# Schedule of the second layer norm within the software pipeline: weight groups ahead of the token groups, slots for the inverse-root steps and the normalise calls

A Trainium2 kernel in raw Bass, reviewed for correctness before it was run.

## The reference

~~~python
import numpy as np
import jax
import jax.numpy as jnp
def _softmax(x, axis=-1):
    return jax.nn.softmax(x, axis=axis)
def _gelu(x):
    return jax.nn.gelu(x, approximate=True)
def _silu(x):
    return jax.nn.silu(x)
def _sigmoid(x):
    return jax.nn.sigmoid(x)
def _layernorm(x, axis=-1, eps=1e-05):
    m = jnp.mean(x, axis=axis, keepdims=True)
    v = jnp.var(x, axis=axis, keepdims=True)
    return (x - m) / jnp.sqrt(v + eps)
def _scatter_add(tgt, idx, src, axis=0):
    return tgt.at[idx].add(src)
def _segment_sum(src, seg, n):
    return jax.ops.segment_sum(src, seg, n)
kernel_name = 'mk_flamingo_gated_d1_seqx_r8_660eb1'
def setup_inputs(seed: int=0):
    np.random.seed(seed)
    _w = jnp.asarray
    def _rec_inputs():
        import jax
        import jax.numpy as jnp
        _rk = jax.random.key(seed)
        x = -0.000125 + 0.9999 * jax.random.normal(jax.random.fold_in(_rk, 1), (2, 256, 512), jnp.float32)
        _lenS = 256 - jax.random.randint(jax.random.fold_in(_rk, 7), (2,), 0, max(1, 256 // 4) + 1, jnp.int32)
        _lenS2 = 512 - jax.random.randint(jax.random.fold_in(_rk, 8), (2,), 0, max(1, 512 // 4) + 1, jnp.int32)
        _ctx_4096P = jax.random.normal(jax.random.fold_in(_rk, 11), (2, 16, 512), jnp.float32)
        _ctx_4096c = jax.random.dirichlet(jax.random.fold_in(_rk, 511), 0.3 * jnp.ones((16,), jnp.float32), (2, 512))
        _ctx_4096t = jnp.einsum('bsk,bkd->bsd', _ctx_4096c, _ctx_4096P)
        _ctx_4096t = _ctx_4096t * jax.lax.rsqrt(jnp.mean(jnp.square(_ctx_4096t)) + 1e-12) * 0.953939
        ctx_4096 = -5.72187e-05 + 0.999849 * (_ctx_4096t + 0.3 * jax.random.normal(jax.random.fold_in(_rk, 611), (2, 512, 512), jnp.float32))
        _g = jax.random.normal(jax.random.fold_in(_rk, 9001), (2, 1), jnp.float32)
        _g = jnp.sign(_g) * jnp.maximum(jnp.abs(_g), 1.0) + (_g == 0) * 1.0
        g_xattn = _g[0]
        g_ffn = _g[1]
        return (x, ctx_4096, g_xattn, g_ffn)
    x, ctx_4096, g_xattn, g_ffn = _rec_inputs()
    def _L0_xattn_setup():
        import jax, jax.numpy as jnp
        import numpy as np
        QMIN = 0.0
        QMAX = 255.0
        def fake_quant(x, scale, zp):
            s = scale.reshape(())
            z = zp.reshape(())
            q = jnp.clip(jnp.round(x / s + z), QMIN, QMAX)
            return (q - z) * s
        key = jax.random.key(seed)
        k1, k2 = jax.random.split(key)
        B, M, K, N = (4, 256, 512, 512)
        x1 = jax.random.normal(k1, (B, M, K), dtype=jnp.float32)
        x2 = jax.random.normal(k2, (B, K, N), dtype=jnp.float32)
        x1_scale = jnp.full((1,), 8.0 / 255.0, dtype=jnp.float32)
        x1_zp = jnp.full((1,), 128.0, dtype=jnp.float32)
        x2_scale = jnp.full((1,), 8.0 / 255.0, dtype=jnp.float32)
        x2_zp = jnp.full((1,), 128.0, dtype=jnp.float32)
        return {'x1': x1, 'x2': x2, 'x1_scale': x1_scale, 'x1_zp': x1_zp, 'x2_scale': x2_scale, 'x2_zp': x2_zp}
    _L0_xattn_all = _L0_xattn_setup()
    _L0_xattn_in = {k: v for k, v in _L0_xattn_all.items() if k in ('x1_scale', 'x1_zp', 'x2_scale', 'x2_zp')}
    del _L0_xattn_all
    def _L0_ffn_setup():
        import jax, jax.numpy as jnp
        import numpy as np
        FP8_MAX = 448.0
        CHUNK = 128
        def _quant_dequant_fp8(x):
            M, K = x.shape
            C = K // CHUNK
            xr = x.reshape(M, C, CHUNK)
            amax = jnp.max(jnp.abs(xr), axis=-1, keepdims=True)
            scale = jnp.maximum(amax, 0.0001) / FP8_MAX
            q = (xr / scale).astype(jnp.float8_e4m3fn)
            deq = q.astype(jnp.float32) * scale
            return deq.reshape(M, K)
        key = jax.random.key(seed)
        k0, k1, k2, k3, k4 = jax.random.split(key, 5)
        B, L, H, I = (2, 512, 512, 1792)
        X0 = jax.random.normal(k0, (B, L, H), dtype=jnp.float32)
        W0 = (jax.random.normal(k1, (I, H), dtype=jnp.float32) * 0.02).astype(jnp.bfloat16)
        bias0 = (jax.random.normal(k2, (I,), dtype=jnp.float32) * 0.02).astype(jnp.bfloat16)
        W1 = (jax.random.normal(k3, (H, I), dtype=jnp.float32) * 0.02).astype(jnp.bfloat16)
        bias1 = (jax.random.normal(k4, (H,), dtype=jnp.float32) * 0.02).astype(jnp.bfloat16)
        return {'X0': X0, 'W0': W0, 'bias0': bias0, 'W1': W1, 'bias1': bias1}
    _L0_ffn_all = _L0_ffn_setup()
    _L0_ffn_in = {k: v for k, v in _L0_ffn_all.items() if k in ('W0', 'bias0', 'W1', 'bias1')}
    del _L0_ffn_all
    return {'x': x, 'ctx_4096': ctx_4096, 'g_xattn': g_xattn, 'g_ffn': g_ffn, 'L0_xattn_x1_scale': _L0_xattn_in['x1_scale'], 'L0_xattn_x1_zp': _L0_xattn_in['x1_zp'], 'L0_xattn_x2_scale': _L0_xattn_in['x2_scale'], 'L0_xattn_x2_zp': _L0_xattn_in['x2_zp'], 'L0_ffn_W0': _L0_ffn_in['W0'], 'L0_ffn_bias0': _L0_ffn_in['bias0'], 'L0_ffn_W1': _L0_ffn_in['W1'], 'L0_ffn_bias1': _L0_ffn_in['bias1']}
def reference(x, ctx_4096, g_xattn, g_ffn, L0_xattn_x1_scale, L0_xattn_x1_zp, L0_xattn_x2_scale, L0_xattn_x2_zp, L0_ffn_W0, L0_ffn_bias0, L0_ffn_W1, L0_ffn_bias1):
    import jax
    import jax.numpy as jnp
    def _L0_xattn_ref(x1, x2, x1_scale, x1_zp, x2_scale, x2_zp):
        import jax, jax.numpy as jnp
        import numpy as np
        QMIN = 0.0
        QMAX = 255.0
        def fake_quant(x, scale, zp):
            s = scale.reshape(())
            z = zp.reshape(())
            q = jnp.clip(jnp.round(x / s + z), QMIN, QMAX)
            return (q - z) * s
        q1 = fake_quant(x1, x1_scale, x1_zp)
        q2 = fake_quant(x2, x2_scale, x2_zp)
        return jnp.matmul(q1, q2)
    def _L0_ffn_ref(X0, W0, bias0, W1, bias1):
        import jax, jax.numpy as jnp
        import numpy as np
        FP8_MAX = 448.0
        CHUNK = 128
        def _quant_dequant_fp8(x):
            M, K = x.shape
            C = K // CHUNK
            xr = x.reshape(M, C, CHUNK)
            amax = jnp.max(jnp.abs(xr), axis=-1, keepdims=True)
            scale = jnp.maximum(amax, 0.0001) / FP8_MAX
            q = (xr / scale).astype(jnp.float8_e4m3fn)
            deq = q.astype(jnp.float32) * scale
            return deq.reshape(M, K)
        B, L, H = X0.shape
        compute_dtype = W0.dtype
        X = X0.astype(compute_dtype).astype(jnp.float32).reshape(-1, H)
        W0d = _quant_dequant_fp8(W0.astype(jnp.float32))
        W1d = _quant_dequant_fp8(W1.astype(jnp.float32))
        Xd = _quant_dequant_fp8(X)
        D = Xd @ W0d.T + bias0.astype(jnp.float32)
        D = jax.nn.gelu(D, approximate=False)
        D = D.astype(compute_dtype).astype(jnp.float32)
        Dd = _quant_dequant_fp8(D)
        E = Dd @ W1d.T + bias1.astype(jnp.float32)
        return E.astype(compute_dtype).reshape(B, L, H)
    x = x + jnp.tanh(g_xattn[0]) * _L0_xattn_ref(_layernorm(x, axis=-1), ctx_4096, L0_xattn_x1_scale, L0_xattn_x1_zp, L0_xattn_x2_scale, L0_xattn_x2_zp)
    x = x + jnp.tanh(g_ffn[0]) * _L0_ffn_ref(_layernorm(x, axis=-1), L0_ffn_W0, L0_ffn_bias0, L0_ffn_W1, L0_ffn_bias1)
    return x
_drawn_inputs = setup_inputs
def setup_inputs(seed=0):
    import zlib
    import numpy as np
    out = dict(_drawn_inputs(seed))
    spreads = {}
    factors = {'L0_ffn_W0': 4.362, 'L0_ffn_bias0': 8.0, 'L0_ffn_W1': 4.159, 'L0_ffn_bias1': 48.32}
    for name, (base, spread) in spreads.items():
        noise = np.random.default_rng([zlib.crc32(name.encode()), seed]).standard_normal(out[name].shape)
        drawn = base * np.exp(spread * noise) if base else spread * noise
        out[name] = jnp.asarray(drawn.astype(out[name].dtype))
    for name, factor in factors.items():
        out[name] = (out[name] * factor).astype(out[name].dtype)
    return out
~~~

## The kernel before

This version deadlocked:

~~~text
DeadlockException: Deadlock detected!
simulate(): machine quiescent with 10 timeline(s) still parked — deadlock:
  core 0 I-138: parked on SemWait { wait: SyncWait { sync_type: semaphore, id: 134, ant_name: Some("amax_ready"), wait_mode: sem_ge_imm, wait_value: Some(11), wait_reg: None }, receive_overhead_ns: 8 }
  core 0 I-1438: parked on SemWait { wait: SyncWait { sync_type: semaphore, id: 139, ant_name: Some("t_ready"), wait_mode: sem_ge_imm, wait_value: Some(17), wait_reg: None }, receive_overhead_ns: 12 }
  core 0 I-500: parked on SemWait { wait: SyncWait { sync_type: semaphore, id: 133, ant_name: Some("xb_ready"), wait_mode: sem_ge_imm, wait_value: Some(4), wait_reg: None }, receive_overhead_ns: 7 }
  core 0 I-502: parked on DeviceAcquire { device: Engine { engine: DVE, component: WAIT_STAGE }, role: OTHER, parts: DeviceParts { mask: 65535, mode: 0 } }
  core 0 I-504: parked on DeviceAcquire { device: Engine { engine: DVE, component: WAIT_STAGE }, role: OTHER, parts: DeviceParts { mask: 65535, mode: 0 } }
  core 0 I-506: parked on DeviceAcquire { device: Engine { engine: DVE, component: WAIT_STAGE }, role: OTHER, parts: DeviceParts { mask: 65535, mode: 0 } }
  core 0 I-508: parked on DeviceAcquire { device: Engine { engine: DVE, component: WAIT_STAGE }, role: OTHER, parts: DeviceParts { mask: 65535, mode: 0 } }
[cut]
~~~

~~~python
from contextlib import ExitStack
import concourse.bass as bass
from concourse import mybir
ALU = mybir.AluOpType
ACT = mybir.ActivationFunctionType
AX = mybir.AxisListType
F32 = mybir.dt.float32
F32R = mybir.dt.float32r
BF16 = mybir.dt.bfloat16
U16 = mybir.dt.uint16
U8 = mybir.dt.uint8
I32 = mybir.dt.int32
P = 128
FP8_MAX = 448.0
AMAX_FLOOR = 1e-4
LN_EPS = 1e-5
ROOT_MAGIC = 0x5F3759DF
ROOT_STEPS = 12
UNIT = 4
BUFS = 4
YBUFS = 3
DIAGS = 6
W1_BEFORE_X = 2
SHARES = [0, 0, 0, 0, 0, 3, 3, 3, 3, 3, 3, 3, 3, 3, 3, 3, 3, 3, 3, 3, 3, 3, 3, 3, 3]
def plan(HC, IC, TT):
    half = (IC + 1) // 2 // UNIT * UNIT + (UNIT if (IC + 1) // 2 % UNIT else 0)
    parts = [(0, half), (half, IC - half)]
    w0 = [("w0", k, 0, 2 * HC) for k in range(IC // 2)]
    xg = [("x", k, 0, 2 * HC) for k in range(TT // 2)]
    w1 = [("w1", h, c, n) for h in range(HC) for c, n in parts]
    dg = [("d", i, c, n) for i in range(TT) for c, n in parts]
    groups = w0 + w1[:W1_BEFORE_X] + xg + w1[W1_BEFORE_X:] + dg
    units = []
    for kind, k, c0, n in groups:
        if kind in ("w0", "x"):
            units.append([(kind, 2 * k + r, 0, HC) for r in range(2)])
        else:
            units.append([(kind, k, c, min(UNIT, c0 + n - c)) for c in range(c0, c0 + n, UNIT)])
    return groups, units
def gated_ffn(nc, x, ctx_in, g_xattn, g_ffn, s1, z1, s2, z2, W0, bias0, W1, bias1, out):
    B, S, H = x.shape
    K = ctx_in.shape[1]
    I = W0.shape[0]
    TOK = B * S
    TT = TOK // P
    TB = S // P
    HC = H // P
    IC = I // P
    KC = K // P
    assert K == H and KC == UNIT and HC == UNIT and IC % 2 == 0 and TT % 2 == 0
    groups, units = plan(HC, IC, TT)
    G = len(groups)
    first_unit = [sum(len(u) for u in units[:g]) for g in range(G + 1)]
    X0 = next(g for g in range(G) if groups[g][0] == "x")
    D0 = next(g for g in range(G) if groups[g][0] == "d")
    XEND = X0 + TT // 2
    QW = 2 * UNIT
    INV = 1.0 / (FP8_MAX * FP8_MAX)
    COLS = [(c, min(UNIT, IC - c)) for c in range(0, IC, UNIT)]
    JOBS = [(i, c, w) for i in range(TT) for c, w in COLS]
    slots = list(range(XEND, D0))
    jobs_at = {g: [n for n in range(len(JOBS)) if n * len(slots) // len(JOBS) == g - XEND] for g in slots}
    ATT_AT = {2 + i: i for i in range(TT)}
    X1_AT = {4 + i: i for i in range(TT)}
    ROOT_AT = {4 + 1: (0, 0), 4 + 2: (0, 7), 4 + 3: (2, 0), 4 + 4: (2, 7)}
    NORM_AT = {5 + i: i for i in range(TT)}
    MOVE_AT = {n: n for n in range(TT)}
    CTX_AT = {0 + n: n for n in range(2 * B)}
    assert 4 + TT - 1 <= X0 + TT // 2 - 3
    ACT_CHUNKS = [SHARES[g] for g in range(G)]
    with ExitStack() as ctx:
        def sb(name, shape, dt):
            return ctx.enter_context(nc.sbuf_tensor(name, shape, dt))
        def sem(name):
            return ctx.enter_context(nc.semaphore(name))
        xs = sb("xs", [P, TT, H], F32)
        cs = sb("cs", [P, B, KC, H], F32)
        w0s = sb("w0s", [P, IC, H], BF16)
        w1s = sb("w1s", [P, HC, I], BF16)
        b0s = sb("b0s", [1, I], BF16)
        b1s = sb("b1s", [1, H], BF16)
        prow = sb("prow", [1, 6], F32)
        ones = sb("ones", [1, P], F32)
        ident = sb("ident", [P, P], F32)
        scale_row = sb("scale_row", [1, P], BF16)
        pc = sb("pc", [P, 6], F32)
        S1, Z1, S2, Z2, GX, GF = [pc[:, n:n + 1] for n in range(6)]
        rs = sb("rs", [P, 2], F32)
        nz = sb("nz", [P, 2], F32)
        th = sb("th", [P, 2], F32)
        ss12 = sb("ss12", [P, 1], F32)
        att_gain = sb("att_gain", [P, 1], F32)
        stats = sb("stats", [P, TT, nc.vector.BN_STATS_DIM], F32)
        mv = sb("mv", [P, TT, nc.vector.BN_AGGR_DIM], F32)
        ve = sb("ve", [P, TT], F32)
        vh = sb("vh", [P, TT], F32)
        rr = sb("rr", [P, TT], F32)
        rstd = sb("rstd", [P, TT], F32)
        nmr = sb("nmr", [P, TT], F32)
        qx_scale = sb("qx_scale", [P, TT], F32)
        qx_mean = sb("qx_mean", [P, TT], F32)
        qx_bias = sb("qx_bias", [P, TT], F32)
        ln = sb("ln", [P, TT, H], F32)
        lq = sb("lq", [P, TT, H], U8)
        cq = sb("cq", [P, B, KC, H], U8)
        q1t = sb("q1t", [P, KC, TOK], F32)
        xb = sb("xb", [P, TT, H], BF16)
        am = sb("am", [P, BUFS, QW], F32)
        amf = sb("amf", [P, BUFS, QW], F32)
        qr = sb("qr", [P, BUFS, QW], F32)
        yy = sb("yy", [P, YBUFS, QW * P], F32)
        mag = sb("mag", [P, BUFS, QW * P], BF16)
        tt = sb("tt", [P, BUFS, QW * P], BF16)
        diag = sb("diag", [P, DIAGS, UNIT, P], BF16)
        w0t = sb("w0t", [P, HC, I], F32R)
        xt = sb("xt", [P, HC, TOK], F32R)
        w1t = sb("w1t", [P, IC, H], F32R)
        dt_ = sb("dt_", [P, 2, IC, P], F32R)
        dact = w0s[:, :, :].rearrange("p t h -> p (t h)")[:, 0:TT * I].rearrange("p (i n) -> p i n", i=TT)
        assert TT * I <= IC * H
        eb = sb("eb", [P, 2, H], BF16)
        tbank = ctx.enter_context(nc.psum_tensor("tbank", [P, 2, 512], F32))
        abank = ctx.enter_context(nc.psum_tensor("abank", [P, 2, 512], F32))
        fbank = ctx.enter_context(nc.psum_tensor("fbank", [P, 2, 512], F32))
        ebank = ctx.enter_context(nc.psum_tensor("ebank", [P, 2, 512], F32))
        FBANKS = [fbank[:, 0, :], fbank[:, 1, :], abank[:, 0, :], abank[:, 1, :]]
        x_in = [sem(f"x_in{b}") for b in range(B)]
        ctx_sem = [sem(f"ctx_sem{b}") for b in range(B)]
        w0_in = [sem(f"w0_in{n}") for n in range(IC // 2)]
        w1_in = [sem(f"w1_in{h}") for h in range(HC)]
        bias_in = sem("bias_in")
        par_in = sem("par_in")
        const_ready = sem("const_ready")
        ident_step = sem("ident_step")
        par_bc = sem("par_bc")
        par_ready = sem("par_ready")
        tanh_ready = sem("tanh_ready")
        dve_step = sem("dve_step")
        qx_ready = sem("qx_ready")
        norm_ready = sem("norm_ready")
        lq_step = sem("lq_step")
        fq_ready = sem("fq_ready")
        cq_step = sem("cq_step")
        cq_ready = sem("cq_ready")
        q1_tr = sem("q1_tr")
        q1_ready = sem("q1_ready")
        att_done = sem("att_done")
        x1_ready = sem("x1_ready")
        xb_ready = sem("xb_ready")
        amax_ready = sem("amax_ready")
        scale_ready = sem("scale_ready")
        y_dve = sem("y_dve")
        y_act = sem("y_act")
        exp_ready = sem("exp_ready")
        t_ready = sem("t_ready")
        diag_ready = sem("diag_ready")
        tr_done = sem("tr_done")
        op_ready = sem("op_ready")
        f1_done = sem("f1_done")
        d_ready = sem("d_ready")
        f2_done = sem("f2_done")
        e_ready = sem("e_ready")
        res_ready = sem("res_ready")
        out_sem = sem("out_sem")
        x_d = x.rearrange("b (t p) h -> p (b t) h", p=P)
        ctx_d = ctx_in.rearrange("b (c p) n -> p b c n", p=P)
        w0_d = W0.rearrange("(t p) h -> p t h", p=P)
        w1_d = W1.rearrange("(t p) i -> p t i", p=P)
        out_d = out.rearrange("b (t p) h -> p (b t) h", p=P)
        def source(g):
            kind, k, c0, n = groups[g]
            if kind == "w0":
                return w0s[:, 2 * k:2 * k + 2, :].rearrange("p t h -> p (t h)")
            if kind == "x":
                return xb[:, 2 * k:2 * k + 2, :].rearrange("p t h -> p (t h)")
            return (w1s if kind == "w1" else dact)[:, k, c0 * P:(c0 + n) * P]
        def acts(g):
            return sum(n > 0 for n in ACT_CHUNKS[:g + 1])
        def wait_y_free(eng, g):
            if g >= YBUFS:
                eng.wait_ge(t_ready, first_unit[g - YBUFS + 1])
        def wait_mag_free(eng, g):
            if g >= BUFS:
                eng.wait_ge(tr_done, first_unit[g - BUFS + 1])
        block = ctx.enter_context(nc.Block())
        @block.sync
        def _(sp):
            sp.dma_start(w0s[:, 0:2, :], w0_d[:, 0:2, :]).then_inc(w0_in[0], 16)
            for b in range(B):
                sp.dma_start(xs[:, b * TB:(b + 1) * TB, :], x_d[:, b * TB:(b + 1) * TB, :]).then_inc(x_in[b], 16)
            for n, v in enumerate((s1, z1, s2, z2, g_xattn, g_ffn)):
                sp.dma_start(prow[:, n:n + 1], v.rearrange("(a n) -> a n", a=1)).then_inc(par_in, 16)
            for n in range(1, IC // 2):
                sp.dma_start(w0s[:, 2 * n:2 * n + 2, :], w0_d[:, 2 * n:2 * n + 2, :]).then_inc(w0_in[n], 16)
                if n <= B:
                    sp.dma_start(cs[:, n - 1], ctx_d[:, n - 1]).then_inc(ctx_sem[n - 1], 16)
            for h in range(HC):
                sp.dma_start(w1s[:, h, :], w1_d[:, h, :]).then_inc(w1_in[h], 16)
            sp.dma_start(b0s[:, :], bias0.rearrange("(a n) -> a n", a=1)).then_inc(bias_in, 16)
            sp.dma_start(b1s[:, :], bias1.rearrange("(a n) -> a n", a=1)).then_inc(bias_in, 16)
            for i in range(TT):
                sp.wait_ge(res_ready, i + 1)
                sp.dma_start(out_d[:, i, :], xs[:, i, :]).then_inc(out_sem, 16)
            sp.wait_ge(out_sem, 16 * TT)
        @block.gpsimd
        def _(pool):
            pool.memset(ones[:, :], 1.0).then_inc(const_ready, 1)
            pool.memset(scale_row[:, :], FP8_MAX * FP8_MAX).then_inc(const_ready, 1)
            pool.memset(ident[:, :], 0.0).then_inc(ident_step, 1)
            pool.wait_ge(ident_step, 1)
            pool.affine_select(out=ident[:, :], in_=ident[:, :], compare_op=ALU.not_equal, fill=1.0, base=0,
                               pattern=[[-1, P]], channel_multiplier=1).then_inc(const_ready, 1)
            def diagonals(g):
                pool.wait_ge(amax_ready, g + 1)
                c = 0
                for j, (_, _, _, w) in enumerate(units[g]):
                    u = first_unit[g] + j
                    if u >= DIAGS:
                        pool.wait_ge(tr_done, u - DIAGS + 1)
                    src = amf[:, g % BUFS, c:c + w].unsqueeze(2).broadcast_to((P, w, P))
                    pool.affine_select(out=diag[:, u % DIAGS, 0:w, :], in_=src, compare_op=ALU.is_equal, fill=0.0,
                                       base=0, pattern=[[0, w], [-1, P]], channel_multiplier=1).then_inc(diag_ready, 1)
                    c += w
            for g in range(G):
                diagonals(g)
        @block.vector
        def _(dve):
            steps = [0]
            def mark(ins):
                steps[0] += 1
                ins.then_inc(dve_step, 1)
                return steps[0]
            def chain(ins):
                dve.wait_ge(dve_step, mark(ins))
            def moments(i):
                chain(dve.bn_stats(stats[:, i, :], xs[:, i, :]))
                return mark(dve.bn_aggr(mv[:, i, :], stats[:, i, :]))
            root_at = [0]
            def root_step(tiles, n):
                a, h, r, y = ve[:, tiles], vh[:, tiles], rstd[:, tiles], rr[:, tiles]
                dve.wait_ge(dve_step, root_at[0])
                if n == 0:
                    ins = dve.tensor_scalar(a, mv[:, tiles, 1], LN_EPS, None, ALU.add)
                elif n == 1:
                    ins = dve.tensor_scalar(r.bitcast(I32), a.bitcast(I32), -0.5, float(ROOT_MAGIC), ALU.mult, ALU.add)
                elif n == 2:
                    ins = dve.tensor_scalar(h, a, -0.5, None, ALU.mult)
                elif n % 3 == 0:
                    ins = dve.tensor_tensor(y, r, r, ALU.mult)
                elif n % 3 == 1:
                    ins = dve.tensor_tensor(y, y, h, ALU.mult)
                else:
                    ins = dve.scalar_tensor_tensor(out=r, in0=y, scalar=1.5, in1=r, op0=ALU.add, op1=ALU.mult)
                root_at[0] = mark(ins)
            def minus_mean(tiles):
                dve.wait_ge(dve_step, root_at[0])
                dve.scalar_tensor_tensor(out=nmr[:, tiles], in0=mv[:, tiles, 0], scalar=-1.0, in1=rstd[:, tiles],
                                         op0=ALU.mult, op1=ALU.mult).then_inc(norm_ready, 1)
            def between(g, n):
                if g in ROOT_AT:
                    first_tile, n0 = ROOT_AT[g]
                    tiles = slice(first_tile, first_tile + 2)
                    if n0 + n < ROOT_STEPS:
                        root_step(tiles, n0 + n)
                    elif n0 + n == ROOT_STEPS:
                        minus_mean(tiles)
            at_amax = {}
            def amax(g):
                kind, k, c0, n = groups[g]
                if kind == "w0":
                    dve.wait_ge(w0_in[k], 16)
                elif kind == "x":
                    dve.wait_ge(xb_ready, 2 * k + 2)
                elif kind == "w1":
                    dve.wait_ge(w1_in[k], 16)
                else:
                    done = [m for m, (i, c, w) in enumerate(JOBS) if i == k and c < c0 + n][-1] + 1
                    dve.wait_ge(d_ready, done)
                at_amax[g] = mark(dve.tensor_reduce(am[:, g % BUFS, 0:n], source(g).rearrange("p (c e) -> p c e", e=P),
                                                    AX.X, ALU.max, apply_absolute_value=True))
            def floor_amax(g):
                n = groups[g][3]
                if g >= BUFS:
                    dve.wait_ge(diag_ready, first_unit[g - BUFS + 1])
                dve.wait_ge(dve_step, at_amax[g])
                dve.tensor_scalar(amf[:, g % BUFS, 0:n], am[:, g % BUFS, 0:n], AMAX_FLOOR, None,
                                  ALU.max).then_inc(amax_ready, 1)
            def invert(g):
                n = groups[g][3]
                dve.wait_ge(amax_ready, g + 1)
                dve.reciprocal(qr[:, g % BUFS, 0:n], amf[:, g % BUFS, 0:n]).then_inc(scale_ready, 1)
            def divide(g):
                n = groups[g][3] - ACT_CHUNKS[g]
                wait_y_free(dve, g)
                dve.wait_ge(scale_ready, g + 1)
                r = qr[:, g % BUFS, 0:n].unsqueeze(2).broadcast_to((P, n, P))
                dve.tensor_tensor(yy[:, g % YBUFS, 0:n * P].rearrange("p (c e) -> p c e", e=P),
                                  source(g)[:, 0:n * P].rearrange("p (c e) -> p c e", e=P), r,
                                  ALU.mult).then_inc(y_dve, 1)
            def mask(g):
                bits = mag[:, g % BUFS, 0:groups[g][3] * P].bitcast(U16)
                dve.wait_ge(exp_ready, g + 1)
                return mark(dve.tensor_scalar(bits, bits, 0x7F80, 0x8040, ALU.bitwise_and, ALU.bitwise_or))
            def floor(g, at):
                m = mag[:, g % BUFS, 0:groups[g][3] * P]
                dve.wait_ge(dve_step, at)
                return mark(dve.tensor_scalar(m, m, -24.0 * 2.0 ** -6, None, ALU.min))
            def add_up(g, at):
                if ACT_CHUNKS[g]:
                    dve.wait_ge(y_act, acts(g))
                wait_mag_free(dve, g)
                dve.wait_ge(dve_step, at)
                c = 0
                for _, _, _, w in units[g]:
                    cols = slice(c * P, (c + w) * P)
                    dve.scalar_tensor_tensor(out=tt[:, g % BUFS, cols], in0=yy[:, g % YBUFS, cols], scalar=FP8_MAX,
                                             in1=mag[:, g % BUFS, cols], op0=ALU.mult,
                                             op1=ALU.subtract).then_inc(t_ready, 1)
                    c += w
                    between(g, 5 + c // UNIT)
            def finish(i):
                dve.wait_ge(e_ready, i + 1)
                dve.scalar_tensor_tensor(out=xs[:, i, :], in0=eb[:, i % 2, :], scalar=th[:, 1:2], in1=xs[:, i, :],
                                         op0=ALU.mult, op1=ALU.add).then_inc(res_ready, 1)
            amax(0)
            floor_amax(0)
            invert(0)
            divide(0)
            for i in range(TT):
                dve.wait_ge(x_in[i // TB], 16)
                at = moments(i)
            dve.wait_ge(par_bc, 1)
            chain(dve.tensor_copy(pc[:, :], ebank[:, 0, 0:6]))
            dve.tensor_scalar(nz[:, 0:1], Z1, -1.0, None, ALU.mult)
            dve.tensor_scalar(nz[:, 1:2], Z2, -1.0, None, ALU.mult)
            at_rs = mark(dve.reciprocal(rs[:, 0:1], S1))
            dve.reciprocal(rs[:, 1:2], S2)
            dve.tensor_tensor(ss12[:, :], S1, S2, ALU.mult).then_inc(par_ready, 1)
            root_at[0] = at
            for n in range(ROOT_STEPS):
                root_step(slice(0, TT), n)
            dve.wait_ge(dve_step, root_at[0])
            dve.wait_ge(dve_step, at_rs)
            chain(dve.tensor_scalar(qx_scale[:, :], rstd[:, :], rs[:, 0:1], None, ALU.mult))
            chain(dve.tensor_tensor(qx_mean[:, :], mv[:, :, 0], qx_scale[:, :], ALU.mult))
            dve.tensor_scalar(qx_bias[:, :], qx_mean[:, :], -1.0, Z1, ALU.mult, ALU.add).then_inc(qx_ready, 1)
            amax(1)
            floor_amax(1)
            invert(1)
            for g in range(G):
                if g == 4:
                    dve.wait_ge(tanh_ready, 1)
                    dve.wait_ge(par_ready, 1)
                    chain(dve.tensor_tensor(att_gain[:, :], th[:, 0:1], ss12[:, :], ALU.mult))
                if g in X1_AT:
                    i = X1_AT[g]
                    dve.wait_ge(att_done, i + 1)
                    dve.scalar_tensor_tensor(out=xs[:, i, :], in0=FBANKS[i], scalar=att_gain[:, 0:1], in1=xs[:, i, :],
                                             op0=ALU.mult, op1=ALU.add).then_inc(x1_ready, 1)
                    dve.wait_ge(x1_ready, i + 1)
                    root_at[0] = moments(i)
                if g + 1 < G:
                    divide(g + 1)
                between(g, 0)
                if g + 2 < G:
                    amax(g + 2)
                between(g, 1)
                at = mask(g)
                between(g, 2)
                if g + 2 < G:
                    floor_amax(g + 2)
                between(g, 3)
                at = floor(g, at)
                between(g, 4)
                if g + 2 < G:
                    invert(g + 2)
                between(g, 5)
                add_up(g, at)
                if g >= D0 + 4 and (g - D0) % 2 == 0:
                    finish((g - D0) // 2 - 2)
            for i in range((G - 1 - D0) // 2 - 1, TT):
                finish(i)
        @block.scalar
        def _(act):
            def quant_x(i):
                act.wait_ge(qx_ready, 1)
                act.activation(lq[:, i, :], xs[:, i, :], ACT.Identity, scale=qx_scale[:, i:i + 1],
                               bias=qx_bias[:, i:i + 1]).then_inc(lq_step, 1)
            def lift_x(i):
                act.wait_ge(lq_step, i + 1)
                act.activation(ln[:, i, :], lq[:, i, :], ACT.Identity, bias=nz[:, 0:1]).then_inc(fq_ready, 1)
            def quant_ctx(n):
                b, c = n // 2, n % 2 * (KC // 2)
                part = slice(c, c + KC // 2)
                act.wait_ge(ctx_sem[b], 16)
                act.activation(cq[:, b, part], cs[:, b, part], ACT.Identity, scale=rs[:, 1:2], bias=Z2).then_inc(cq_step, 1)
                act.wait_ge(cq_step, n + 1)
                act.activation(cs[:, b, part], cq[:, b, part], ACT.Identity, bias=nz[:, 1:2]).then_inc(cq_ready, 1)
            def move_q1(i):
                act.wait_ge(q1_tr, i + 1)
                act.activation(q1t[:, :, i * P:(i + 1) * P], FBANKS[i].rearrange("p (c t) -> p c t", c=KC),
                               ACT.Copy).then_inc(q1_ready, 1)
            def normalise(i):
                act.wait_ge(norm_ready, i // 2 + 1)
                act.activation(xb[:, i, :], xs[:, i, :], ACT.Identity, scale=rstd[:, i:i + 1],
                               bias=nmr[:, i:i + 1]).then_inc(xb_ready, 1)
            def divide(g):
                n = groups[g][3]
                act.wait_ge(scale_ready, g + 1)
                wait_y_free(act, g)
                src = source(g)
                for c in range(n - ACT_CHUNKS[g], n):
                    ins = act.activation(yy[:, g % YBUFS, c * P:(c + 1) * P], src[:, c * P:(c + 1) * P], ACT.Copy,
                                         scale=qr[:, g % BUFS, c:c + 1])
                ins.then_inc(y_act, 1)
            def exponent(g):
                n = groups[g][3] * P
                if ACT_CHUNKS[g]:
                    act.wait_ge(y_act, acts(g))
                act.wait_ge(y_dve, g + 1)
                wait_mag_free(act, g)
                act.activation(mag[:, g % BUFS, 0:n], yy[:, g % YBUFS, 0:n], ACT.Copy,
                               scale=16.0 * FP8_MAX).then_inc(exp_ready, 1)
            def move(g):
                for j, (kind, k, c, w) in enumerate(units[g]):
                    u = first_unit[g] + j
                    act.wait_ge(tr_done, u + 1)
                    src = tbank[:, u % 2, 0:w * P].rearrange("p (c t) -> p c t", c=w)
                    if kind == "w0":
                        dst = w0t[:, :, k * P:(k + 1) * P]
                    elif kind == "x":
                        dst = xt[:, :, k * P:(k + 1) * P]
                    elif kind == "w1":
                        dst = w1t[:, c:c + w, k * P:(k + 1) * P]
                    else:
                        if k >= 2:
                            act.wait_ge(f2_done, k - 1)
                        dst = dt_[:, k % 2, c:c + w, :]
                    act.activation(dst, src, ACT.Copy).then_inc(op_ready, 1)
            def gelu(n):
                i, c, w = JOBS[n]
                act.wait_ge(f1_done, n + 1)
                act.activation(dact[:, i, c * P:(c + w) * P], FBANKS[n % 4][:, 0:w * P], ACT.Gelu,
                               scale=INV).then_inc(d_ready, 1)
            def second(i):
                act.wait_ge(f2_done, i + 1)
                if i >= 2:
                    act.wait_ge(res_ready, i - 1)
                act.activation(eb[:, i % 2, :], ebank[:, i % 2, :], ACT.Copy, scale=INV).then_inc(e_ready, 1)
            if ACT_CHUNKS[0]:
                divide(0)
            exponent(0)
            act.wait_ge(par_ready, 1)
            act.activation(th[:, :], pc[:, 4:6], ACT.Tanh).then_inc(tanh_ready, 1)
            for i in range(TT):
                quant_x(i)
                if i:
                    lift_x(i - 1)
            lift_x(TT - 1)
            for g in range(G + 1):
                if g + 1 < G:
                    if ACT_CHUNKS[g + 1]:
                        divide(g + 1)
                    exponent(g + 1)
                if g >= 1:
                    move(g - 1)
                    for n in jobs_at.get(g - 1, ()):
                        gelu(n)
                if g in MOVE_AT:
                    move_q1(MOVE_AT[g])
                if g in CTX_AT:
                    quant_ctx(CTX_AT[g])
                if g in NORM_AT:
                    normalise(NORM_AT[g])
                if g >= D0 + 3 and (g - D0) % 2 == 1:
                    second((g - D0) // 2 - 1)
            for i in range((G - D0 - 1) // 2, TT):
                second(i)
        @block.tensor
        def _(pe):
            pe.wait_ge(par_in, 6 * 16)
            pe.wait_ge(const_ready, 3)
            pe.matmul(ebank[:, 0, 0:6], ones[:, :], prow[:, :], start=True, stop=True).then_inc(par_bc, 1)
            def turn_q1(i):
                pe.wait_ge(fq_ready, i + 1)
                for c in range(KC):
                    last = pe.transpose(FBANKS[i][:, c * P:(c + 1) * P], ln[:, i, c * P:(c + 1) * P], ident[:, :])
                last.then_inc(q1_tr, 1)
            def attend(i):
                pe.wait_ge(q1_ready, i + 1)
                pe.wait_ge(cq_ready, 2 * (i // TB) + 2)
                for c in range(KC):
                    last = pe.matmul(FBANKS[i], q1t[:, c, i * P:(i + 1) * P], cs[:, i // TB, c, :],
                                     start=(c == 0), stop=(c == KC - 1))
                last.then_inc(att_done, 1)
            def turn(g):
                q = g % BUFS
                c0 = 0
                for j, (_, _, _, w) in enumerate(units[g]):
                    u = first_unit[g] + j
                    pe.wait_ge(t_ready, u + 1)
                    pe.wait_ge(diag_ready, u + 1)
                    if u >= 2:
                        pe.wait_ge(op_ready, u - 1)
                    for c in range(w):
                        dst = tbank[:, u % 2, c * P:(c + 1) * P]
                        cols = slice((c0 + c) * P, (c0 + c + 1) * P)
                        pe.matmul(dst, tt[:, q, cols], diag[:, u % DIAGS, c, :], start=True, stop=False)
                        last = pe.matmul(dst, mag[:, q, cols], diag[:, u % DIAGS, c, :], start=False, stop=True)
                    last.then_inc(tr_done, 1)
                    c0 += w
            def first(n):
                i, c0, w = JOBS[n]
                if n < 4:
                    pe.wait_ge(x1_ready, n + 1)
                else:
                    pe.wait_ge(d_ready, n - 3)
                bank = FBANKS[n % 4][:, 0:w * P]
                pe.matmul(bank, scale_row[:, :], b0s[:, c0 * P:(c0 + w) * P], start=True, stop=False)
                for c in range(HC):
                    last = pe.matmul(bank, xt[:, c, i * P:(i + 1) * P], w0t[:, c, c0 * P:(c0 + w) * P],
                                     start=False, stop=(c == HC - 1))
                last.then_inc(f1_done, 1)
            def second(g):
                _, i, c0, n = groups[g]
                bank = ebank[:, i % 2, :]
                if c0 == 0:
                    if i >= 2:
                        pe.wait_ge(e_ready, i - 1)
                    pe.matmul(bank, scale_row[:, :], b1s[:, :], start=True, stop=False)
                for j, (_, _, c1, w) in enumerate(units[g]):
                    pe.wait_ge(op_ready, first_unit[g] + j + 1)
                    for c in range(c1, c1 + w):
                        last = pe.matmul(bank, dt_[:, i % 2, c, :], w1t[:, c, :], start=False, stop=(c == IC - 1))
                if c0 + n == IC:
                    last.then_inc(f2_done, 1)
            for i in range(TT):
                turn_q1(i)
            for g in range(G):
                turn(g)
                if g in ATT_AT:
                    attend(ATT_AT[g])
                if g == XEND:
                    pe.wait_ge(bias_in, 2 * 16)
                    pe.wait_ge(op_ready, first_unit[XEND])
                for n in jobs_at.get(g, ()):
                    first(n)
                if g > D0:
                    second(g - 1)
            second(G - 1)
_INS = ['x', 'ctx_4096', 'g_xattn', 'g_ffn', 'L0_xattn_x1_scale', 'L0_xattn_x1_zp', 'L0_xattn_x2_scale',
        'L0_xattn_x2_zp', 'L0_ffn_W0', 'L0_ffn_bias0', 'L0_ffn_W1', 'L0_ffn_bias1']
def kernel(**inputs):
    import numpy as _np
    import concourse.bacc as _bacc
    from concourse import mybir as _mybir
    from concourse.bass_utils import run_bass_kernel_spmd as _run
    nc = _bacc.Bacc("TRN2", target_bir_lowering=False, num_devices=1)
    arrays, args = {}, []
    for name in _INS:
        a = _np.ascontiguousarray(inputs[name])
        arrays[f"in_{name}"] = a
        args.append(nc.dram_tensor(f"in_{name}", a.shape, _mybir.dt.from_np(a.dtype), kind="ExternalInput").ap())
    o = nc.dram_tensor("out_0", inputs["x"].shape, _mybir.dt.float32, kind="ExternalOutput").ap()
    gated_ffn(nc, *args, o)
    r = _run(nc, [arrays], core_ids=[0])
    return r.results[0]["out_0"]
~~~

## The change

The kernel fuses int8-style attention, two layer norms and an fp8-quantised FFN into one pipeline of 25 groups, and hides the second layer norm's inverse-root arithmetic between the Vector engine's quantisation instructions. This version places three W1 groups ahead of the token groups, so the normalised tokens are needed one group later. The twelve root steps of each tile pair are split eight and four over two groups, numbered by unit index, and each tile's normalise call moves one group later to match.

~~~diff
--- before.py
+++ after.py
@@ -19,9 +19,9 @@
 UNIT = 4
 BUFS = 4
 YBUFS = 3
 DIAGS = 6
-W1_BEFORE_X = 2
+W1_BEFORE_X = 3
 SHARES = [0, 0, 0, 0, 0, 3, 3, 3, 3, 3, 3, 3, 3, 3, 3, 3, 3, 3, 3, 3, 3, 3, 3, 3, 3]
 def plan(HC, IC, TT):
     half = (IC + 1) // 2 // UNIT * UNIT + (UNIT if (IC + 1) // 2 % UNIT else 0)
     parts = [(0, half), (half, IC - half)]
@@ -61,13 +61,13 @@
     slots = list(range(XEND, D0))
     jobs_at = {g: [n for n in range(len(JOBS)) if n * len(slots) // len(JOBS) == g - XEND] for g in slots}
     ATT_AT = {2 + i: i for i in range(TT)}
     X1_AT = {4 + i: i for i in range(TT)}
-    ROOT_AT = {4 + 1: (0, 0), 4 + 2: (0, 7), 4 + 3: (2, 0), 4 + 4: (2, 7)}
-    NORM_AT = {5 + i: i for i in range(TT)}
+    ROOT_AT = {4 + 1: (0, 0), 4 + 2: (0, 8), 4 + 3: (2, 0), 4 + 4: (2, 8)}
+    NORM_AT = {6 + i: i for i in range(TT)}
     MOVE_AT = {n: n for n in range(TT)}
     CTX_AT = {0 + n: n for n in range(2 * B)}
-    assert 4 + TT - 1 <= X0 + TT // 2 - 3
+    assert 4 + TT - 2 <= X0 + TT // 2 - 3
     ACT_CHUNKS = [SHARES[g] for g in range(G)]
     with ExitStack() as ctx:
         def sb(name, shape, dt):
             return ctx.enter_context(nc.sbuf_tensor(name, shape, dt))
@@ -310,15 +310,15 @@
                     dve.wait_ge(y_act, acts(g))
                 wait_mag_free(dve, g)
                 dve.wait_ge(dve_step, at)
                 c = 0
-                for _, _, _, w in units[g]:
+                for j, (_, _, _, w) in enumerate(units[g]):
                     cols = slice(c * P, (c + w) * P)
                     dve.scalar_tensor_tensor(out=tt[:, g % BUFS, cols], in0=yy[:, g % YBUFS, cols], scalar=FP8_MAX,
                                              in1=mag[:, g % BUFS, cols], op0=ALU.mult,
                                              op1=ALU.subtract).then_inc(t_ready, 1)
                     c += w
-                    between(g, 5 + c // UNIT)
+                    between(g, 6 + j)
             def finish(i):
                 dve.wait_ge(e_ready, i + 1)
                 dve.scalar_tensor_tensor(out=xs[:, i, :], in0=eb[:, i % 2, :], scalar=th[:, 1:2], in1=xs[:, i, :],
                                          op0=ALU.mult, op1=ALU.add).then_inc(res_ready, 1)
~~~

## The check

The check is the build for the chip, then a run in the instruction-level simulator with its race detector on. The run must end, and the outputs must be finite and agree with the reference within bounds. The ways it can end:

A. it passes
B. a data race: two accesses to the same memory (SBUF, PSUM or DRAM) that nothing orders, a PSUM bank conflict among them
C. a semaphore race: a wait that different increments can meet, or an increment or clear that is not ordered with a wait and can change what the wait sees
D. deadlock or hang: instructions wait on each other for ever, whether the build finds the cycle, the simulator stops, or the run times out
E. NaN or inf turns up in an output or on the way
F. wrong values: finite, but they differ from the reference by more than the check allows
G. a read of memory that was never written or still holds another tile's data, or an access out of bounds
H. the build refuses the kernel: no space, an operand or instruction that the hardware rules do not allow, or a check of the builder such as low-precision accumulation
I. the chip stops the program with an error

## The review, before the run

With the given shapes, HC=4, IC=14 and TT=4. Groups 0–6 are w0, 7–9 w1, 10–11 x, 12–16 w1 and 17–24 d. So G=25, X0=10, XEND=12, D0=17, every group has two units, and `first_unit[g]` is 2g. The assertion reads 6 <= 9, and `SHARES` has 25 entries.

**Root steps.** `between` is called with n=0..5 in the main loop and with `6 + j`, j=0,1, in `add_up`.
- Group 5 runs steps 0–7. Group 6 starts at 8, runs 8–11 at n=0..3, and reaches `minus_mean` at n=4. Groups 7 and 8 do the same for tiles 2 and 3.
- No step is repeated or skipped. Group 8 has units of width 4 and 2, which `c // UNIT` would have numbered alike; `j` separates them.
- `root_at[0] = moments(i)` at group 6 replaces the mark of step 7 with a later one. DVE is the only incrementer of `dve_step`, so the wait still covers step 7.

**Deadlock, the least trusted place.** `amax(g + 2)` on DVE waits for `xb_ready`.
- `amax(10)` runs at DVE trip 8 and needs 2. `normalise(1)` is at ACT trip 7, after `exponent(8)` (fed by DVE trip 7's `divide(8)`) and `move(6)` (fed by `add_up(6)`). Its `norm_ready` 1 comes from DVE trip 6.
- `normalise(2)` at ACT trip 8 needs `norm_ready` 2, from DVE trip 8 at n=4. Before that point DVE needs `exponent(8)` from ACT trip 7, and nothing that ACT issues after `normalise(2)`.
- `amax(11)` at DVE trip 9 needs 4. `normalise(3)` is at ACT trip 9. It follows `divide(10)` (`scale_ready` 11, DVE trip 8), `exponent(10)` (`divide(10)`, issued on DVE trip 9 before `amax(11)`) and `move(8)` (`add_up(8)`, DVE trip 8). No cycle remains.

**First FFN matmul.** Five slots now hold 4, 3, 3, 3, 3 jobs, and all 16 are covered.
- PE at group 12 waits for `op_ready` 24, so every w0 and x unit has been moved. ACT does that in `move(11)` at trip 12.
- `first(4..6)` at group 13 need `d_ready` 1–3, from `gelu(0..3)` at ACT trip 13. `first(9)` needs 6, from ACT trip 14. `first(12)` needs 9, from trip 15. `first(15)` needs 12, from trip 16.
- The d groups' `amax` at DVE trips 15–22 need `d_ready` 2, 4, ..., 16. The last comes from ACT trip 17.

**Buffers.**
- `dact` overlays all of `w0s`. The first `gelu` follows `f1_done`, after PE's wait on `op_ready` 24, so all w0 readers have finished.
- `first(n)` rewrites `FBANKS[n % 4]` only after `x1_ready` for n<4, then after `d_ready` n-3. `tbank` reuse waits for `op_ready` u-1.
- `xb` is written once. ACT's `divide(10)` sees it through `scale_ready`, behind DVE's `xb_ready` wait.
- `rstd` and `nmr` columns 2–3 are written while ACT may read columns 0–1; these are different bytes.
- `yy`, `mag`, `tt` and `diag` slots are guarded by `t_ready` or `tr_done`. `qr` reuse follows the `y_act` wait in `add_up`.
- `dt_` reuse waits for `f2_done`; `eb` reuse waits for `res_ready`. `second` and `finish` keep their trips because D0 and G are unchanged.

**Semaphores.** `xb_ready`, `norm_ready`, `x1_ready` and `dve_step` each have one producing engine. DMA sums are awaited in full (96 for `par_in`, 32 for `bias_in`).

**Numerics.** Three Newton steps from the magic seed leave an error well below fp32 rounding, and `nmr` is -mean·rstd. Attention sums are integers below 2^24. The fp8 arithmetic is unchanged.

**Space and legality.** Allocations and operand shapes are as before, and that version built.

The remaining doubt is code past group 8, which the deadlocked version did not reach in full.

A 86%, B 4%, C 2%, D 3%, E 0.5%, F 3%, G 0.5%, H 0.5%, I 0.5%.

Forecast: A

## The result

The version passed the check.

## Why

The earlier version decides the main point. Its list shows a wait on `xb_ready` for 4 and `diagonals(10)` waiting for `amax_ready` 11. It also shows PE at unit 16, waiting for `t_ready` 17. With `W1_BEFORE_X = 2` the token groups were 9 and 10, so the wait for 4 is `amax(10)`, issued on DVE trip 8.

In DVE's code order `amax(g + 2)` stands right after `between(g, 0)`. The `minus_mean` for tiles 2–3 stood later, at `between(8, 5)`, because `8: (2, 7)` reaches step 12 there. On ACT, `normalise(2)` waits first on `act.wait_ge(norm_ready, i // 2 + 1)`, that is 2, and only then increments `xb_ready`. So DVE waited for ACT's third and fourth increments, while ACT waited for an instruction behind DVE's own wait. No ACT wait is among the printed lines; that half is inferred from the code.

Now the token groups are 10 and 11. `amax(11)` stands on DVE trip 9, and `minus_mean` for tiles 2–3 runs on trip 8 at n=4. The release therefore precedes the wait on the same engine.

ACT's side is close. `normalise(3)` is on ACT trip 9, behind `exponent(10)`. That needs `y_dve` 11 from `divide(10)`, which DVE issues on trip 9 just before `amax(11)`. A `NORM_AT` one trip later (`7 + i`) would put `normalise(3)` behind `exponent(11)`. That needs `divide(11)` on DVE trip 10, after `amax(11)`, so a deadlock again (counted, not run).

The root steps also had a second fault that the deadlock hid. Group 5 ran n=0..7, and `4 + 2: (0, 7)` began group 6 at step 7 again, multiplying `y` by `h` twice. By count this gives a wrong second Newton step; whether it would exceed the bounds was not run. `(0, 8)` and `(2, 8)` remove the repeat. Each step still waits on `root_at[0]`, and `moments(i)` only replaces it by a later mark.

Changing the starts alone would not have cured the deadlock: with token groups 9 and 10, `amax(10)` would still precede `between(8, 4)` (counted, not run).

The shift leaves five slots for the 16 first-FFN jobs. `dact` covers all of `w0s`, and the first `gelu` follows `pe.wait_ge(op_ready, first_unit[XEND])`, which is 24 now and moves with X0. For these shapes that line repeats an order already there: `turn(12)` just before it waits for `op_ready` 24 at unit 25, so a constant left at 22 would not let `first` start early. The `d_ready` waits in `first` and `amax` are met by gelu calls on ACT trips 13–17, ahead of the d groups that need them.

The assertion guards little. Its old form read 7 <= 8 on the version that hung.

Not settled: how close the values lie to the bounds, and which edits were necessary, since none was run alone.

## On a chip

The simulator pass does not show that the chip's Tanh and Gelu results lead to the same fp8 rounding decisions; by the Trainium skill's page on ScalarE activation LUTs these are table-based cubics with an error budget per function. Nothing shown compares the simulator's functions or its float-to-uint8 conversion with the chip's.

## The review in hindsight

The forecast was right. The deciding step was to put the engines' program orders side by side: "`normalise(3)` is at ACT trip 9. It follows `divide(10)`", set against `amax(11)` on DVE trip 9, with "`norm_ready` 2, from DVE trip 8 at n=4". The `norm_ready` 2 dependence is the one on which the cycle had closed before; the `divide(10)` order is a second place where one could close.

Two weak spots remain. The review never derived the earlier hang from the printed waits, although `xb_ready` 4 names `amax(10)` directly. Doing so would have shown why the one-group shift matters, and that the assertion it quotes as "6 <= 9" had held on a version that hung.

Its remark on the unit numbering, "`j` separates them", is true but decides nothing here. In group 8 those two slots come after step 12 whichever way they are numbered, and groups 5 and 7, where all eight slots matter, have two full units. There the old formula gives 6 and 7 as well. For these shapes the edit changes no instruction.

## What to carry to other kernels

When work is slotted between the instructions of a software pipeline, write out each engine's order and check that an engine never waits for something whose release depends on a later instruction of its own stream; here one group decided it. If a step sequence is split over several slots, count which step indices each slot really issues, since a deadlock can hide a repeated step. Evaluate an assertion on the schedule for a schedule known to hang; if it holds there, it does not guard against that hang.
